# A change to a kernel

A Trainium2 kernel in Tile. Each change is traced through the code before it is run; then its result is given, and at the end why.

## The inputs

From the reference program:

~~~python
kernel_name = 'mk_recurrent_d1_jaxref_r4_dee1c3'
_drawn_inputs = setup_inputs
def setup_inputs(seed: int=0):
    np.random.seed(seed)
    _w = jnp.asarray
    def _L0_attn_setup():
        import jax, jax.numpy as jnp
        import numpy as np
        B, S, H = (4, 512, 512)
        key = jax.random.key(seed)
        k1, k2, k3 = jax.random.split(key, 3)
        xav_qkv = float(np.sqrt(6.0 / (H + 3 * H)))
        xav_out = float(np.sqrt(6.0 / (H + H)))
        return {'hidden_states': jax.random.normal(k1, (B, S, H), dtype=jnp.float32), 'w_qkv': jax.random.uniform(k2, (3 * H, H), minval=-xav_qkv, maxval=xav_qkv, dtype=jnp.float32), 'b_qkv': jnp.zeros((3 * H,), dtype=jnp.float32), 'w_out': jax.random.uniform(k3, (H, H), minval=-xav_out, maxval=xav_out, dtype=jnp.float32), 'b_out': jnp.zeros((H,), dtype=jnp.float32)}
    _L0_attn_in = _L0_attn_setup()
    def _L0_ffn_setup():
        import jax, jax.numpy as jnp
        import numpy as np
        TOP_K = 2
        EPS = 1e-06
        key = jax.random.key(seed)
        ks = jax.random.split(key, 5)
        B, S, D, E = (4, 512, 512, 8)
        sd = 1.0 / np.sqrt(D)
        return {'x': jax.random.normal(ks[0], (B, S, D), jnp.float32), 'router_w': jax.random.normal(ks[1], (D, E), jnp.float32) * sd, 'router_b': jnp.zeros((E,), jnp.float32), 'expert_w': jax.random.normal(ks[2], (E, D, D), jnp.float32) * sd, 'expert_b': jnp.zeros((E, D), jnp.float32), 'proj_w': jax.random.normal(ks[3], (D, D), jnp.float32) * sd, 'proj_b': jnp.zeros((D,), jnp.float32), 'norm_w': jnp.ones((D,), jnp.float32)}
    _L0_ffn_in = _L0_ffn_setup()
    _d = {'L0_attn_hidden_states': _L0_attn_in['hidden_states'], 'L0_attn_w_qkv': _L0_attn_in['w_qkv'], 'L0_attn_b_qkv': _L0_attn_in['b_qkv'], 'L0_attn_w_out': _L0_attn_in['w_out'], 'L0_attn_b_out': _L0_attn_in['b_out'], 'L0_ffn_router_w': _L0_ffn_in['router_w'], 'L0_ffn_router_b': _L0_ffn_in['router_b'], 'L0_ffn_expert_w': _L0_ffn_in['expert_w'], 'L0_ffn_expert_b': _L0_ffn_in['expert_b'], 'L0_ffn_proj_w': _L0_ffn_in['proj_w'], 'L0_ffn_proj_b': _L0_ffn_in['proj_b'], 'L0_ffn_norm_w': _L0_ffn_in['norm_w']}
    _x0 = _d['L0_attn_hidden_states']
    _d['L0_attn_hidden_states'] = jax.random.normal(jax.random.fold_in(jax.random.key(seed), 1), (2, 1024, 512), dtype=_x0.dtype)
    del _x0
    return _d
def setup_inputs(seed=0):
    import zlib
    import numpy as np
    out = dict(_drawn_inputs(seed))
    spreads = {'L0_attn_b_qkv': (0.0, 0.1),
     'L0_attn_b_out': (0.0, 0.1),
     'L0_ffn_router_b': (0.0, 0.446),
     'L0_ffn_expert_b': (0.0, 0.8),
     'L0_ffn_proj_b': (0.0, 0.387),
     'L0_ffn_norm_w': (1.0, 0.2)}
    factors = {}
    for name, (base, spread) in spreads.items():
        noise = np.random.default_rng([zlib.crc32(name.encode()), seed]).standard_normal(out[name].shape)
        drawn = base * np.exp(spread * noise) if base else spread * noise
        out[name] = jnp.asarray(drawn.astype(out[name].dtype))
    for name, factor in factors.items():
        out[name] = (out[name] * factor).astype(out[name].dtype)
    return out
~~~

## The kernel

This version passes the check below.

~~~python
import math
from contextlib import ExitStack
import concourse.bass as bass
import concourse.tile as tile
from concourse import mybir
from concourse.bass import ds, ts
from concourse.masks import make_identity
from concourse._compat import with_exitstack
FP = mybir.dt.float32
BF = mybir.dt.bfloat16
I32 = mybir.dt.int32
AF = mybir.ActivationFunctionType
ALU = mybir.AluOpType
AX = mybir.AxisListType
ENG = mybir.EngineType
PSUM = bass.MemoryType.PSUM
DRAM = bass.MemoryType.DRAM
P = 128
LN_EPS = 1e-5
RMS_EPS = 1e-6
LOWEST = -3.0e38
@with_exitstack
def kernel_body(
    ctx: ExitStack,
    tc: tile.TileContext,
    hidden: bass.AP,
    w_qkvT: bass.AP,
    b_qkv: bass.AP,
    w_outT: bass.AP,
    b_out: bass.AP,
    router_w: bass.AP,
    router_b: bass.AP,
    expert_w: bass.AP,
    expert_b: bass.AP,
    proj_w: bass.AP,
    proj_b: bass.AP,
    norm_w: bass.AP,
    out: bass.AP,
):
    nc = tc.nc
    B, S, H = hidden.shape
    E = router_w.shape[1]
    KC = H // P
    NTOK = B * S
    NT = NTOK // P
    ST = S // P
    G = 4
    SH = S // 512
    NS = 2 * NT + E - 1
    NSP = NS + 1
    scale = 1.0 / math.sqrt(H)
    x_d = hidden.rearrange("b (t p) h -> p (b t) h", p=P)
    out_d = out.rearrange("b (t p) h -> p (b t) h", p=P)
    const = ctx.enter_context(tc.tile_pool(name="const", bufs=1))
    keep = ctx.enter_context(tc.tile_pool(name="keep", bufs=1))
    dram = ctx.enter_context(tc.tile_pool(name="dram", bufs=1, space=DRAM))
    ps_big = ctx.enter_context(tc.tile_pool(name="ps_big", bufs=2, space=PSUM))
    ps_mm = ctx.enter_context(tc.tile_pool(name="ps_mm", bufs=4, space=PSUM))
    def pool(name, bufs=1, side="left"):
        guard = tc.tile_pool(name=name, bufs=bufs, side=side, reuse_waits="tile")
        return guard, guard.__enter__()
    def close(guard):
        guard.__exit__(None, None, None)
    free = set()
    def traced():
        return nc.cur_bb.bb.instructions
    def keep_order():
        last = {}
        for ins in traced():
            if ins.name in free:
                continue
            if ins.engine in last:
                tc.add_manual_dep(
                    ins,
                    last[ins.engine],
                    mybir.DependencyInfo(
                        mybir.DependencyClass.NoSync, mybir.DependencyReason.DATA
                    ),
                    reason="written order",
                )
            last[ins.engine] = ins.name
    pe, dve, act, gps, sp = nc.tensor, nc.vector, nc.scalar, nc.gpsimd, nc.sync
    QP = P // 4
    def spread(eng, z, rows):
        f = rows.shape[1] // 4
        for q in range(4):
            eng.dma_start(
                z[ts(q, QP)], rows[:, ts(q, f)].rearrange("(i a) f -> a i f", a=QP)
            )
    def turn(dst, z):
        dve.transpose(
            dst.rearrange("p j (i a) -> p i j a", a=QP), z.rearrange("p i (j b) -> p i j b", b=QP)
        )
    def in_turn(a):
        return a.rearrange("p (q j b) -> p j q b", q=4, b=QP)
    def own(a):
        return a.rearrange("p (j q b) -> p j q b", q=4, b=QP)
    xnT = [keep.tile([P, KC, S], FP, tag=f"xnT{b}", name=f"xnT{b}") for b in range(B)]
    vo = [keep.tile([P, ST, H], FP, tag=f"vo{b}", name=f"vo{b}") for b in range(B)]
    wqk = keep.tile([P, KC, H], FP, name="wqk")
    q0 = keep.tile([P, KC, S], FP, name="q0")
    wqkT = q0.rearrange("p c (n f) -> p (c n) f", f=H)
    xn_d = dram.tile([NTOK, H], FP, name="xn_d")
    ho_d = dram.tile([NS * P, H], FP, name="ho_d")
    raw_guard, raw = pool("raw", side="right")
    ln_guard, ln = pool("ln")
    E1 = E + 1
    HH = H // 2
    rwvo = ln.tile([P, KC, H + E1], FP, name="rwvo")
    rw = rwvo[:, :, HH : HH + E1]
    halves = ((0, HH), (HH + E1, HH))
    x = {}
    def load_x(t):
        x[t] = ln.tile([P, H], FP, tag="x", name=f"x{t}", bufs=8)
        sp.dma_start(x[t], x_d[:, t, :])
    wv_in = raw.tile([P, KC, H], FP, name="wv_in")
    wZ = [raw.tile([P, H // QP, P], FP, tag=f"wZ{i}", name=f"wZ{i}") for i in range(2)]
    wo = raw.tile([P, KC, H], FP, name="wo")
    bqkv = const.tile([P, 3, KC], FP, name="bqkv")
    bqk = const.tile([P, 2, KC], FP, name="bqk")
    for c in range(KC):
        sp.dma_start(wv_in[:, c, :], w_qkvT[ts(c, P), ts(2, H)])
    for n in range(2):
        act.dma_start(
            wo[:, :, ts(n, HH)], w_outT[:, ts(n, HH)].rearrange("(c p) h -> p c h", p=P)
        )
    act.dma_start(bqkv, b_qkv.rearrange("p (i c) -> p i c", i=3))
    act.dma_start(rw[:, :, 0:E], router_w.rearrange("(c p) e -> p c e", p=P))
    for t in range(2):
        load_x(t)
    spread(sp, wZ[0], w_qkvT[:, ts(0, H)])
    for t in range(2, 4):
        load_x(t)
    spread(sp, wZ[1], w_qkvT[:, ts(1, H)])
    for t in range(4, 8):
        load_x(t)
    ident = const.tile([P, P], FP, name="ident")
    make_identity(nc, ident)
    for q in range(4):
        for j in range(KC):
            gps.tensor_copy(bqk[ts(q, QP), :, j], bqkv[ts(j, QP), 0:2, q])
    ln_eps = const.tile([P, 1], FP, name="ln_eps")
    gps.memset(ln_eps, LN_EPS)
    rms_eps = const.tile([P, 1], FP, name="rms_eps")
    gps.memset(rms_eps, RMS_EPS)
    order = const.tile([P, E], FP, name="order")
    for e in range(E):
        gps.memset(order[:, e : e + 1], float(E - e))
    ones = const.tile([P, P], FP, name="ones")
    gps.memset(ones, 1.0)
    rb = const.tile([P, E1], FP, name="rb")
    act.dma_start(rb[:, 0:E], router_b.partition_broadcast(P))
    bo = const.tile([P, H], FP, name="bo")
    act.dma_start(bo, b_out.partition_broadcast(P))
    mv = const.tile([P, NT, 2], FP, name="mv")
    std = const.tile([P, NT], FP, name="std")
    rstd = const.tile([P, NT], FP, name="rstd")
    lg1 = const.tile([P, NT, E1], FP, name="lg1")
    lg = lg1[:, :, 0:E]
    ssq = const.tile([P, NT], FP, name="ssq")
    rms = const.tile([P, NT], FP, name="rms")
    rrms = const.tile([P, NT], FP, name="rrms")
    u = const.tile([P, KC], FP, name="u")
    csc = const.tile([P, NT], FP, name="csc")
    wgt = const.tile([P, 2, NT], FP, name="wgt")
    posi = const.tile([P, 2, NT], I32, name="posi")
    tok = const.tile([P, NSP], I32, name="tok")
    esl = const.tile([P, NSP], I32, name="esl")
    upper = const.tile([P, P], FP, name="upper")
    gps.memset(upper, 1.0)
    gps.affine_select(
        out=upper, in_=upper, pattern=[[1, P]], base=0, channel_multiplier=-1,
        compare_op=ALU.is_gt, fill=0.0,
    )
    iota = const.tile([P, P], FP, name="iota")
    gps.iota(
        iota, [[1, P]], base=0, channel_multiplier=0, allow_small_or_imprecise_dtypes=True
    )
    tpart = const.tile([P, 2, NT, 2], FP, name="tpart")
    gps.iota(
        tpart[:, :, :, 0], [[0, 2], [1, NT]], base=0, channel_multiplier=0,
        allow_small_or_imprecise_dtypes=True,
    )
    gps.iota(
        tpart[:, :, :, 1], [[0, 2], [0, NT]], base=0, channel_multiplier=1,
        allow_small_or_imprecise_dtypes=True,
    )
    carry = const.tile([P, E, NT], FP, name="carry")
    gps.memset(carry, 1.0)
    gps.memset(carry[:, :, 0:1], 0.0)
    def turn_w(dst, i):
        for r in range(KC):
            turn(dst[:, :, ts(r, P)], wZ[i][:, ts(r, 4), :])
    def weighted(w_, bias, name):
        s_ = raw.tile([P, H], FP, tag="s", name=name, bufs=3)
        for c in range(KC):
            b_ = bias[:, c : c + 1]
            if c:
                dve.scalar_tensor_tensor(s_, w_[:, c, :], b_, s_, ALU.mult, ALU.add)
            else:
                dve.tensor_scalar(s_, w_[:, c, :], b_, None, ALU.mult)
        return s_
    def columns(s_, name):
        ps = ps_mm.tile([P, 512], FP, tag="mm", name=name)
        for c in range(KC):
            pe.matmul(
                ps[:, c : c + 1], lhsT=s_[:, ts(c, P)], rhs=ones[:, 0:1], start=True, stop=True
            )
        return ps[:, 0:KC]
    def norm(g):
        gs = ts(g, 2)
        for t in (2 * g, 2 * g + 1):
            st = ln.tile([P, 6], FP, tag="bnst", name=f"bnst{t}", bufs=4)
            dve.bn_stats(st, x[t])
            dve.bn_aggr(mv[:, t, :], st)
        act.activation(
            std[:, gs], mv[:, gs, 1:2].rearrange("p t o -> p (t o)"), AF.Sqrt, bias=ln_eps
        )
        dve.reciprocal(rstd[:, gs], std[:, gs])
        for t in (2 * g, 2 * g + 1):
            xn = ln.tile([P, H], FP, tag="xn", name=f"xn{t}", bufs=3)
            dve.tensor_scalar(
                in_turn(xn), own(x[t]), mv[:, t, 0:1], rstd[:, t : t + 1],
                ALU.subtract, ALU.mult,
            )
            sp.dma_start(xn_d[ts(t, P), :], xn)
        for t in (2 * g, 2 * g + 1):
            xz[t] = ln.tile([P, 4, P], FP, tag="xz", name=f"xz{t}", bufs=4)
            spread(sp, xz[t], xn_d[ts(t, P), :])
        for t in (2 * g + 8, 2 * g + 9):
            if t < NT:
                load_x(t)
    xz = {}
    def turn_x(t):
        turn(xnT[t // ST][:, :, ts(t % ST, P)], xz.pop(t))
    wvT = raw.tile([P, KC, H], FP, name="wvT")
    for c in range(KC):
        ps = ps_mm.tile([P, 512], FP, tag="mm", name=f"wvt{c}").rearrange(
            "p (o f) -> p o f", o=KC
        )
        for oc in range(KC):
            pe.transpose(ps[:, oc, :], wv_in[:, c, ts(oc, P)], ident)
        if c % 2:
            act.copy(wvT[:, :, ts(c, P)], ps)
        else:
            dve.tensor_copy(wvT[:, :, ts(c, P)], ps)
    for n, (at_, size) in enumerate(halves):
        for hc in range(KC):
            ps = ps_mm.tile([P, 512], FP, tag="mm", name=f"pvo{hc}_{n}")
            for c in range(KC):
                pe.matmul(
                    ps[:, :size],
                    lhsT=wvT[:, c, ts(hc, P)],
                    rhs=wo[:, c, ts(n, HH)],
                    start=(c == 0),
                    stop=(c == KC - 1),
                )
            act.copy(rwvo[:, hc, at_ : at_ + size], ps[:, :size])
            if (n, hc) == (0, 0):
                norm(0)
                turn_w(wqkT[:, 0:KC], 0)
                sq_ = weighted(wqkT[:, 0:KC], bqk[:, 1], "sq")
            if (n, hc) == (1, 0):
                norm(1)
                turn_x(0)
                turn_x(1)
    dve.tensor_copy(rw[:, :, E], columns(sq_, "pw"))
    turn_w(wqkT[:, KC:], 1)
    sk_ = weighted(wqkT[:, KC:], bqk[:, 0], "sk")
    for t in range(NT):
        if t % 2 == 0 and t + 4 < NT:
            norm(t // 2 + 2)
        if t + 2 < NT:
            turn_x(t + 2)
        pv = ps_big.tile([P, 2, 512], FP, tag="big", name=f"pv{t}")
        for n, cols in enumerate((ds(0, HH + E1), ds(HH + E1, HH))):
            for c in range(KC):
                pe.matmul(
                    pv[:, n, : HH + E1 * (1 - n)],
                    lhsT=xnT[t // ST][:, c, ts(t % ST, P)],
                    rhs=rwvo[:, c, cols],
                    start=(c == 0),
                    stop=(c == KC - 1),
                )
        dst = vo[t // ST][:, t % ST, :].rearrange("p (n f) -> p n f", n=2)
        act.copy(dst, pv[:, :, 0:HH])
        if t == 0:
            bb = raw.tile([P, KC], FP, name="bb")
            dve.tensor_tensor(bb, bqkv[:, 0, :], bqkv[:, 1, :], ALU.mult)
            pbb = ps_mm.tile([P, 512], FP, tag="mm", name="pbb")
            pe.matmul(pbb[:, 0:KC], lhsT=ones, rhs=bb, start=True, stop=True)
            dve.tensor_reduce(rb[:, E:E1], pbb[:, 0:KC], AX.X, ALU.add)
        dve.tensor_tensor(lg1[:, t, :], pv[:, 0, HH : HH + E1], rb, ALU.add)
        if t == 3:
            dve.tensor_copy(u, columns(sk_, "pu"))
            vb = weighted(wo, bqkv[:, 2], "vb")
            pvb = ps_mm.tile([P, 512], FP, tag="mm", name="pvb")
        if t == 6:
            pe.matmul(pvb, lhsT=ones, rhs=vb, start=True, stop=True)
            dve.tensor_tensor(bo, pvb, bo, ALU.add)
            close(raw_guard)
            ew_guard, ewp = pool("ew", side="right")
            ew = ewp.tile([P, E, KC, H], FP, name="ew")
        if t == 12:
            for e in range(E):
                sp.dma_start(ew[:, e], expert_w[e].rearrange("(c p) f -> p c f", p=P))
    close(ln_guard)
    eb_guard, ebp = pool("eb", side="right")
    eb = ebp.tile([P, E, H], FP, name="eb")
    sp.dma_start(eb, expert_b.partition_broadcast(P))
    def queries(b, qT, oc):
        ps = ps_big.tile([P, SH, 512], FP, tag="big", name=f"pq{b}_{oc}")
        for half in range(SH):
            for c in range(KC):
                pe.matmul(
                    ps[:, half, :],
                    lhsT=wqk[:, c, ts(oc, P)],
                    rhs=xnT[b][:, c, ts(half, 512)],
                    start=(c == 0),
                    stop=(c == KC - 1),
                )
        act.activation(
            qT[:, oc, :], ps.rearrange("p a f -> p (a f)"), AF.Identity, bias=u[:, oc : oc + 1]
        )
    def product(hc):
        ps = ps_mm.tile([P, 512], FP, tag="mm", name=f"pqk{hc}")
        for c in range(KC):
            pe.matmul(
                ps,
                lhsT=wqkT[:, c, ts(hc, P)],
                rhs=wqkT[:, KC + c, :],
                start=(c == 0),
                stop=(c == KC - 1),
            )
        act.copy(wqk[:, hc, :], ps)
    rt_guard, rt = pool("rt")
    def bc(a):
        return a.unsqueeze(2).to_broadcast([P, NT, E])
    hot = rt.tile([P, 2, NT, E], FP, name="hot")
    def first_max(src, n):
        m = rt.tile([P, NT], FP, name=f"m{n}")
        dve.tensor_reduce(m, src, AX.X, ALU.max)
        key = rt.tile([P, NT, E], FP, name=f"key{n}")
        dve.tensor_tensor(key, src, bc(m), ALU.is_equal)
        dve.tensor_tensor(
            key, key, order.unsqueeze(1).to_broadcast([P, NT, E]), ALU.mult
        )
        km = rt.tile([P, NT], FP, name=f"km{n}")
        dve.tensor_reduce(km, key, AX.X, ALU.max)
        dve.tensor_tensor(hot[:, n], key, bc(km), ALU.is_equal)
        return m
    m1 = first_max(lg, 0)
    rest = rt.tile([P, NT, E], FP, name="rest")
    dve.scalar_tensor_tensor(rest, hot[:, 0], LOWEST, lg, ALU.mult, ALU.add)
    m2 = first_max(rest, 1)
    ex = rt.tile([P, NT], FP, name="ex")
    dve.tensor_tensor(ex, m2, m1, ALU.subtract)
    act.activation(ex, ex, AF.Exp)
    both = rt.tile([P, E, NT], FP, name="both")
    dve.tensor_tensor(both.rearrange("p e t -> p t e"), hot[:, 0], hot[:, 1], ALU.add)
    upto = rt.tile([P, E, NT], FP, name="upto")
    def flat(a):
        return a.rearrange("p a b -> p (a b)")
    dve.tensor_tensor_scan(flat(upto), flat(carry), flat(both), 0.0, ALU.mult, ALU.add)
    before = rt.tile([P, E, NT], FP, name="before")
    dve.tensor_tensor(before, upto, both, ALU.subtract)
    product(0)
    product(1)
    pk = ps_mm.tile([P, 512], FP, tag="mm", name="pk")
    pe.matmul(pk[:, 0:E], lhsT=ones, rhs=upto[:, :, NT - 1], start=True, stop=True)
    pr_ = ps_mm.tile([P, 512], FP, tag="mm", name="prank")
    pe.matmul(pr_[:, : E * NT], lhsT=upper, rhs=flat(both), start=True, stop=False)
    pe.matmul(pr_[:, : E * NT], lhsT=ones, rhs=flat(before), start=False, stop=True)
    cnt = rt.tile([P, E], I32, name="cnt")
    dve.tensor_scalar(cnt, pk[:, 0:E], float(P - 1), None, ALU.add)
    dve.tensor_scalar(cnt, cnt, 7, None, ALU.logical_shift_right)
    nsl = rt.tile([P, E], FP, name="nsl")
    dve.tensor_copy(nsl, cnt)
    end = rt.tile([P, E], FP, name="end")
    dve.tensor_tensor_scan(end, ones[:, 0:E], nsl, 0.0, ALU.mult, ALU.add)
    first = rt.tile([P, E], FP, name="first")
    dve.tensor_tensor(first, end, nsl, ALU.subtract)
    dve.tensor_scalar(first, first, float(P), None, ALU.mult)
    row = rt.tile([P, E, NT], FP, name="row")
    dve.tensor_tensor(
        row,
        pr_[:, : E * NT].rearrange("p (e t) -> p e t", e=E),
        first.unsqueeze(2).to_broadcast([P, E, NT]),
        ALU.add,
    )
    for n in range(2):
        dve.tensor_tensor(
            hot[:, n], hot[:, n], row.rearrange("p e t -> p t e"), ALU.mult
        )
    pos = rt.tile([P, 2, NT], FP, name="pos")
    dve.tensor_reduce(pos, hot, AX.X, ALU.add)
    dve.tensor_copy(posi, pos)
    loi = rt.tile([P, 2, NT], I32, name="loi")
    dve.tensor_scalar(loi, posi, P - 1, None, ALU.bitwise_and)
    lo = rt.tile([P, 2, NT], FP, name="lo")
    dve.tensor_copy(lo, loi)
    hi = rt.tile([P, 2, NT], FP, name="hi")
    dve.tensor_tensor(hi, pos, lo, ALU.subtract)
    dve.tensor_scalar(hi, hi, 1.0 / P, None, ALU.mult)
    tsel = rt.tile([P, 2 * NT, 2, NSP], BF, name="tsel")
    hsel = rt.tile([P, 2 * NT, NSP], BF, name="hsel")
    dve.tensor_tensor(
        hsel,
        iota[:, 0:NSP].unsqueeze(1).to_broadcast([P, 2 * NT, NSP]),
        flat(hi).unsqueeze(2).to_broadcast([P, 2 * NT, NSP]),
        ALU.is_equal,
    )
    tp = tpart.rearrange("p n t k -> p (n t) k")
    for k in range(2):
        dve.tensor_tensor(
            tsel[:, :, k, :],
            hsel,
            tp[:, :, k].unsqueeze(2).to_broadcast([P, 2 * NT, NSP]),
            ALU.mult,
        )
    product(2)
    product(3)
    queries(0, q0, 0)
    pt_ = ps_mm.tile([P, 512], FP, tag="mm", name="ptok")
    LG = 8
    for g in range(2 * NT // LG):
        lsel = rt.tile([P, LG, P], BF, tag="lsel", name=f"lsel{g}", bufs=4)
        dve.tensor_tensor(
            lsel,
            iota.unsqueeze(1).to_broadcast([P, LG, P]),
            flat(lo)[:, ts(g, LG)].unsqueeze(2).to_broadcast([P, LG, P]),
            ALU.is_equal,
        )
        for j in range(LG):
            i = g * LG + j
            pe.matmul(
                pt_[:, : 2 * NSP],
                lhsT=lsel[:, j, :],
                rhs=tsel[:, i].rearrange("p k s -> p (k s)"),
                start=(i == 0),
                stop=(i == 2 * NT - 1),
            )
    tk = rt.tile([P, 2, NSP], FP, name="tk")
    dve.tensor_copy(tk.rearrange("p k s -> p (k s)"), pt_[:, : 2 * NSP])
    dve.scalar_tensor_tensor(
        tok, tk[:, 0, :], float(P), tk[:, 1, :], ALU.mult, ALU.add
    )
    past = rt.tile([P, NSP, E], FP, name="past")
    dve.tensor_tensor(
        past,
        iota[:, 0:NSP].unsqueeze(2).to_broadcast([P, NSP, E]),
        end.unsqueeze(1).to_broadcast([P, NSP, E]),
        ALU.is_ge,
    )
    npast = rt.tile([P, NSP], FP, name="npast")
    dve.tensor_reduce(npast, past, AX.X, ALU.add)
    dve.tensor_scalar(esl, npast, float(E - 1), None, ALU.min)
    den2 = rt.tile([P, NT], FP, name="den2")
    dve.tensor_scalar(den2, ex, 1.0, None, ALU.add)
    dve.reciprocal(wgt[:, 0], den2)
    dve.tensor_tensor(wgt[:, 1], ex, wgt[:, 0], ALU.mult)
    dve.tensor_scalar(csc, lg1[:, :, E], scale, None, ALU.mult)
    close(rt_guard)
    for oc in range(1, KC):
        queries(0, q0, oc)
    mo_guard, mo = pool("mo", bufs=3)
    LR = 8
    regs, xg, xs_d, sz, gT = {}, {}, {}, {}, {}
    def expert_of(s):
        if s % LR == 0:
            n = min(LR, NS - s)
            was = len(traced())
            _, got = nc.values_load_multi_w_load_instructions(
                esl[0:1, s : s + n],
                engines=(ENG.PE, ENG.DVE),
                min_val=0,
                max_val=E - 1,
                skip_runtime_bounds_check_because="a count of comparisons, held below E",
            )
            regs.update({s + i: r for i, r in enumerate(got)})
            free.update(ins.name for ins in traced()[was:])
        return regs.pop(s)
    def gather(s):
        xg[s] = mo.tile([P, H], FP, tag="xg", name=f"xg{s}")
        gps.indirect_dma_start(
            out=xg[s],
            out_offset=None,
            in_=xn_d,
            in_offset=bass.IndirectOffsetOnAxis(ap=tok[:, s : s + 1], axis=0),
        )
    def put(s):
        xs_d[s] = dram.tile([P, H], FP, tag="xs_d", name=f"xs_d{s}", bufs=4)
        sp.dma_start(xs_d[s], xg.pop(s))
    def take(s):
        sz[s] = mo.tile([P, 4, P], FP, tag="sz", name=f"sz{s}")
        spread(sp, sz[s], xs_d.pop(s))
    def turn_s(s):
        gT[s] = mo.tile([P, KC, P], FP, tag="gT", name=f"gT{s}", bufs=2)
        turn(gT[s], sz.pop(s))
    def expert(s):
        r = expert_of(s)
        ph = ps_mm.tile([P, 512], FP, tag="mm", name=f"ph{s}")
        g_ = gT.pop(s)
        for c in range(KC):
            pe.matmul(
                ph,
                lhsT=g_[:, c, :],
                rhs=ew[:, ds(r, 1), c, :].rearrange("p e f -> p (e f)"),
                start=(c == 0),
                stop=(c == KC - 1),
            )
        h = mo.tile([P, H], FP, tag="h", name=f"h{s}")
        dve.tensor_tensor(
            h, ph, eb[:, ds(r, 1), :].rearrange("p e f -> p (e f)"), ALU.add
        )
        act.activation(h, h, AF.Silu)
        act.dma_start(ho_d[ts(s, P), :], h)
    steps = ((gather, 4), (put, 3), (take, 2), (turn_s, 1), (expert, 0))
    def pipeline(steps, i, n):
        for step, lead in steps:
            if 0 <= i + lead < n:
                step(i + lead)
    for s in range(-steps[0][1], NS):
        pipeline(steps, s, NS)
    close(mo_guard)
    close(eb_guard)
    close(ew_guard)
    q1_guard, q1p = pool("q1")
    q1 = q1p.tile([P, KC, S], FP, name="q1")
    qT = (q0, q1)
    at_guard, at = pool("at", bufs=2)
    cm_guard, cm = pool("cm", bufs=2)
    pw = cm.tile([P, KC, H], FP, name="pw", bufs=1)
    pb = cm.tile([P, H], FP, name="pb", bufs=1)
    nw = cm.tile([P, H], FP, name="nw", bufs=1)
    hg, cs_d, cz, ct, xr, y = {}, {}, {}, {}, {}, {}
    pr_d, pz, pT, rden, base = {}, {}, {}, {}, {}
    def fetch(t):
        hg[t] = []
        for n in range(2):
            g_ = cm.tile([P, H], FP, tag=f"hg{n}", name=f"hg{n}_{t}")
            gps.indirect_dma_start(
                out=g_,
                out_offset=None,
                in_=ho_d,
                in_offset=bass.IndirectOffsetOnAxis(ap=posi[:, n, t : t + 1], axis=0),
            )
            hg[t].append(g_)
    def combine(t):
        a_, b_ = hg.pop(t)
        act.activation(a_, a_, AF.Copy, scale=wgt[:, 0, t : t + 1])
        cb = cm.tile([P, H], FP, tag="cb", name=f"cb{t}")
        dve.scalar_tensor_tensor(cb, b_, wgt[:, 1, t : t + 1], a_, ALU.mult, ALU.add)
        cs_d[t] = dram.tile([P, H], FP, tag="cs_d", name=f"cs_d{t}", bufs=4)
        sp.dma_start(cs_d[t], cb)
    def take_c(t):
        xr[t] = cm.tile([P, H], FP, tag="xr", name=f"xr{t}")
        sp.dma_start(xr[t], xn_d[ts(t, P), :])
        cz[t] = cm.tile([P, 4, P], FP, tag="cz", name=f"cz{t}")
        spread(sp, cz[t], cs_d.pop(t))
    def turn_c(t):
        ct[t] = cm.tile([P, KC, P], FP, tag="ct", name=f"ct{t}")
        turn(ct[t], cz.pop(t))
        gps.tensor_tensor(in_turn(xr[t]), in_turn(xr[t]), own(pb), ALU.add)
    def project(t):
        po = ps_mm.tile([P, 512], FP, tag="mm", name=f"po{t}")
        c_ = ct.pop(t)
        for c in range(KC):
            pe.matmul(
                po, lhsT=c_[:, c, :], rhs=pw[:, c, :], start=(c == 0), stop=(c == KC - 1)
            )
        y[t] = cm.tile([P, H], FP, tag="y", name=f"y{t}", bufs=5)
        dve.tensor_tensor(own(y[t]), own(po), in_turn(xr.pop(t)), ALU.add)
        sq = cm.tile([P, H], FP, tag="sq", name=f"sq{t}", bufs=1)
        act.activation(sq, y[t], AF.Square, accum_out=ssq[:, t : t + 1])
    def gates(ts_):
        g_ = ds(ts_[0], len(ts_))
        act.activation(rms[:, g_], ssq[:, g_], AF.Sqrt, bias=rms_eps, scale=1.0 / H)
        dve.reciprocal(rrms[:, g_], rms[:, g_])
        for t in ts_:
            base[t] = cm.tile([P, H], FP, tag="base", name=f"base{t}", bufs=3)
            sp.dma_start(base[t], x_d[:, t, :])
            dve.scalar_tensor_tensor(y[t], y[t], rrms[:, t : t + 1], nw, ALU.mult, ALU.mult)
            act.activation(y[t], y[t], AF.Silu)
            bg = cm.tile([P, H], FP, tag="bg", name=f"bg{t}", bufs=1)
            gps.tensor_tensor(bg, bo, y[t], ALU.mult)
            gps.tensor_tensor(base[t], base[t], bg, ALU.add)
    def scores(t):
        b, qt = divmod(t, ST)
        sc = ps_big.tile([P, SH, 512], FP, tag="big", name=f"sc{t}")
        for half in range(SH):
            for c in range(KC):
                pe.matmul(
                    sc[:, half, :],
                    lhsT=qT[b][:, c, ts(qt, P)],
                    rhs=xnT[b][:, c, ts(half, 512)],
                    start=(c == 0),
                    stop=(c == KC - 1),
                )
        fl = sc.rearrange("p a f -> p (a f)")
        nm = at.tile([P, 1], FP, tag="nm", name=f"nm{t}")
        dve.tensor_reduce(nm, fl, AX.X, ALU.max)
        ct_ = csc[:, t : t + 1]
        dve.tensor_scalar(nm, nm, -scale, ct_, ALU.mult, ALU.subtract)
        dve.tensor_tensor(nm, nm, ct_, ALU.add)
        pr = at.tile([P, S], FP, tag="pr", name=f"pr{t}")
        den = at.tile([P, 1], FP, tag="den", name=f"den{t}")
        act.activation(in_turn(pr), own(fl), AF.Exp, bias=nm, scale=scale, accum_out=den)
        pr_d[t] = dram.tile([P, S], FP, tag="pr_d", name=f"pr_d{t}", bufs=3)
        sp.dma_start(pr_d[t], pr)
        rden[t] = at.tile([P, 1], FP, tag="rden", name=f"rden{t}", bufs=3)
        dve.reciprocal(rden[t], den)
    def take_p(t):
        pz[t] = at.tile([P, 4, 2 * P], FP, tag="pz", name=f"pz{t}")
        spread(sp, pz[t], pr_d.pop(t))
    def turn_p(t):
        pT[t] = at.tile([P, ST, P], FP, tag="pT", name=f"pT{t}")
        turn(pT[t], pz.pop(t))
    def attend(t, parts):
        b, qt = divmod(t, ST)
        p_, g_, x_, r_ = pT.pop(t), y.pop(t), base.pop(t), rden.pop(t)
        o = at.tile([P, H], FP, tag="o", name=f"o{t}")
        w_ = H // parts
        for n in range(parts):
            po = ps_mm.tile([P, 512], FP, tag="mm", name=f"so{t}_{n}")
            for kt in range(ST):
                pe.matmul(
                    po[:, :w_],
                    lhsT=p_[:, kt, :],
                    rhs=vo[b][:, kt, ts(n, w_)],
                    start=(kt == 0),
                    stop=(kt == ST - 1),
                )
            o_ = o[:, ts(n, w_)]
            dve.scalar_tensor_tensor(
                o_, po[:, :w_], r_, g_[:, ts(n, w_)], ALU.mult, ALU.mult
            )
            dve.tensor_tensor(o_, o_, x_[:, ts(n, w_)], ALU.add)
            sp.dma_start(out_d[:, t, ts(n, w_)], o_)
    def both_of(step, k):
        for t in (2 * k, 2 * k + 1):
            if t < NT:
                step(t)
    sp.dma_start(pb, proj_b.partition_broadcast(P))
    sp.dma_start(nw, norm_w.partition_broadcast(P))
    for q in range(4):
        sp.dma_start(pw[ts(q, QP)], proj_w[ts(q, P), :].rearrange("(j b) f -> b j f", b=QP))
    both_of(fetch, 0)
    scores(0)
    both_of(combine, 0)
    take_p(0)
    both_of(take_c, 0)
    both_of(fetch, 1)
    for t in range(NT):
        k, odd = divmod(t, 2)
        turn_p(t)
        if odd:
            both_of(turn_c, k + 1)
        elif t:
            gates((t, t + 1))
        if t + 1 < NT:
            scores(t + 1)
            take_p(t + 1)
        if t < KC:
            queries(1, q1, t)
        if t == 0:
            both_of(turn_c, 0)
            both_of(project, 0)
            gates((0, 1))
        if odd:
            both_of(project, k + 1)
            both_of(fetch, k + 2)
        else:
            both_of(combine, k + 1)
            both_of(take_c, k + 1)
        attend(t, 2 if t == NT - 1 else 1)
    for guard in (cm_guard, at_guard, q1_guard):
        close(guard)
    keep_order()
_INS = [
    "L0_attn_hidden_states",
    "L0_attn_w_qkv",
    "L0_attn_b_qkv",
    "L0_attn_w_out",
    "L0_attn_b_out",
    "L0_ffn_router_w",
    "L0_ffn_router_b",
    "L0_ffn_expert_w",
    "L0_ffn_expert_b",
    "L0_ffn_proj_w",
    "L0_ffn_proj_b",
    "L0_ffn_norm_w",
]
def kernel(**inputs):
    import numpy as _np
    import concourse.bacc as _bacc
    import concourse.tile as _tile
    from concourse import mybir as _mybir
    from concourse.bass_utils import run_bass_kernel_spmd as _run
    laid = {n: _np.asarray(inputs[n]) for n in _INS}
    laid["L0_attn_w_qkv"] = laid["L0_attn_w_qkv"].T
    laid["L0_attn_w_out"] = laid["L0_attn_w_out"].T
    laid["L0_attn_b_qkv"] = laid["L0_attn_b_qkv"].reshape(-1, 128).T
    nc = _bacc.Bacc("TRN2", target_bir_lowering=False, num_devices=1)
    arrays, args = {}, []
    for name in _INS:
        a = _np.ascontiguousarray(laid[name])
        arrays[f"in_{name}_dram"] = a
        args.append(
            nc.dram_tensor(
                f"in_{name}_dram", a.shape, _mybir.dt.from_np(a.dtype), kind="ExternalInput"
            ).ap()
        )
    shape = inputs["L0_attn_hidden_states"].shape
    args.append(
        nc.dram_tensor(
            "out_0_dram", shape, _mybir.dt.from_np(_np.dtype("float32")), kind="ExternalOutput"
        ).ap()
    )
    with _tile.TileContext(nc) as tc:
        kernel_body(tc, *args)
    r = _run(nc, [arrays], core_ids=[0])
    return r.results[0]["out_0_dram"]
~~~

## The check

Each version is built for the chip and then run in the instruction-level simulator with its race detector on. The run must end, and the outputs must be finite and agree with the reference within bounds. A version can fail by a data race, a semaphore race, a deadlock, NaN or inf, wrong values, a read of memory that it has not written, or a refusal by the build. The simulator fills memory that was never written with NaN and refuses most reads of bytes that still belong to an earlier tile. Tile gives a tile its slot at its first write; tiles of one tag take their slots in the order in which the code first writes them, while other ready work may be reordered; a deadlock over slots is found when the kernel is built. The race detector takes semaphore waits and drains, with what follows from them, as order. Queue order serves between TensorE's matmuls and transposes, except in the row-tile case below; on another engine it does not order a compute instruction's write after an earlier compute instruction's read, whatever the distance. It also counts as data races, when nothing orders them, two engines on one PSUM bank and 32-partition quadrant, reads included; two matmuls from different row tiles of one tiling mode into one bank and quadrant; and two Pool instructions in which different Q7 cores both read or both write the same 16 partitions, the cores being counted from each operand's start partition. A wait on an engine's compute instruction covers its earlier compute instructions. Most reads of SBUF or PSUM bytes last written under another tensor's name are refused, padding included.

## Change 1, to the kernel above

~~~diff
--- before.py
+++ after.py
@@ -81,16 +81,25 @@
             last[ins.engine] = ins.name
     pe, dve, act, gps, sp = nc.tensor, nc.vector, nc.scalar, nc.gpsimd, nc.sync
     QP = P // 4
+    def put(d, rows):
+        sp.dma_start(d.rearrange("q p f -> p q f"), rows.rearrange("p (q f) -> p q f", q=4))
+    def take(z, d):
+        sp.dma_start(z.rearrange("p i f -> p (i f)"), d.rearrange("q (a i) f -> (q a) (i f)", i=4))
+    def turn(dst, z):
+        dve.transpose(
+            dst.rearrange("p j (a i) -> p i j a", a=QP), z.rearrange("p i (j b) -> p i j b", b=QP)
+        )
     def spread(eng, z, rows):
-        f = rows.shape[1] // 4
         for q in range(4):
             eng.dma_start(
-                z[ts(q, QP)], rows[:, ts(q, f)].rearrange("(i a) f -> a i f", a=QP)
-            )
-    def turn(dst, z):
-        dve.transpose(
-            dst.rearrange("p j (i a) -> p i j a", a=QP), z.rearrange("p i (j b) -> p i j b", b=QP)
-        )
+                z[ts(q, QP)], rows[:, ts(q, P)].rearrange("(i a) f -> a i f", a=QP)
+            )
+    def turn_w(dst, z):
+        for r in range(KC):
+            dve.transpose(
+                dst[:, :, ts(r, P)].rearrange("p j (i a) -> p i j a", a=QP),
+                z[:, ts(r, 4), :].rearrange("p i (j b) -> p i j b", b=QP),
+            )
     def in_turn(a):
         return a.rearrange("p (q j b) -> p j q b", q=4, b=QP)
     def own(a):
@@ -118,20 +127,21 @@
     wo = raw.tile([P, KC, H], FP, name="wo")
     bqkv = const.tile([P, 3, KC], FP, name="bqkv")
     bqk = const.tile([P, 2, KC], FP, name="bqk")
+    def load_wo(n):
+        act.dma_start(
+            wo[:, :, ts(n, HH)], w_outT[:, ts(n, HH)].rearrange("(c p) h -> p c h", p=P)
+        )
+    load_wo(0)
+    act.dma_start(bqkv, b_qkv.rearrange("p (i c) -> p i c", i=3))
+    act.dma_start(rw[:, :, 0:E], router_w.rearrange("(c p) e -> p c e", p=P))
     for c in range(KC):
         sp.dma_start(wv_in[:, c, :], w_qkvT[ts(c, P), ts(2, H)])
-    for n in range(2):
-        act.dma_start(
-            wo[:, :, ts(n, HH)], w_outT[:, ts(n, HH)].rearrange("(c p) h -> p c h", p=P)
-        )
-    act.dma_start(bqkv, b_qkv.rearrange("p (i c) -> p i c", i=3))
-    act.dma_start(rw[:, :, 0:E], router_w.rearrange("(c p) e -> p c e", p=P))
     for t in range(2):
         load_x(t)
-    spread(sp, wZ[0], w_qkvT[:, ts(0, H)])
+    load_wo(1)
     for t in range(2, 4):
         load_x(t)
-    spread(sp, wZ[1], w_qkvT[:, ts(1, H)])
+    spread(sp, wZ[0], w_qkvT[:, ts(0, H)])
     for t in range(4, 8):
         load_x(t)
     ident = const.tile([P, P], FP, name="ident")
@@ -149,9 +159,9 @@
     ones = const.tile([P, P], FP, name="ones")
     gps.memset(ones, 1.0)
     rb = const.tile([P, E1], FP, name="rb")
-    act.dma_start(rb[:, 0:E], router_b.partition_broadcast(P))
+    gps.dma_start(rb[:, 0:E], router_b.partition_broadcast(P))
     bo = const.tile([P, H], FP, name="bo")
-    act.dma_start(bo, b_out.partition_broadcast(P))
+    gps.dma_start(bo, b_out.partition_broadcast(P))
     mv = const.tile([P, NT, 2], FP, name="mv")
     std = const.tile([P, NT], FP, name="std")
     rstd = const.tile([P, NT], FP, name="rstd")
@@ -188,9 +198,6 @@
     carry = const.tile([P, E, NT], FP, name="carry")
     gps.memset(carry, 1.0)
     gps.memset(carry[:, :, 0:1], 0.0)
-    def turn_w(dst, i):
-        for r in range(KC):
-            turn(dst[:, :, ts(r, P)], wZ[i][:, ts(r, 4), :])
     def weighted(w_, bias, name):
         s_ = raw.tile([P, H], FP, tag="s", name=name, bufs=3)
         for c in range(KC):
@@ -207,6 +214,7 @@
                 ps[:, c : c + 1], lhsT=s_[:, ts(c, P)], rhs=ones[:, 0:1], start=True, stop=True
             )
         return ps[:, 0:KC]
+    DIRECT = 4
     def norm(g):
         gs = ts(g, 2)
         for t in (2 * g, 2 * g + 1):
@@ -218,21 +226,40 @@
         )
         dve.reciprocal(rstd[:, gs], std[:, gs])
         for t in (2 * g, 2 * g + 1):
-            xn = ln.tile([P, H], FP, tag="xn", name=f"xn{t}", bufs=3)
+            xn = ln.tile([P, H], FP, tag="xn", name=f"xn{t}", bufs=5)
             dve.tensor_scalar(
                 in_turn(xn), own(x[t]), mv[:, t, 0:1], rstd[:, t : t + 1],
                 ALU.subtract, ALU.mult,
             )
-            sp.dma_start(xn_d[ts(t, P), :], xn)
+            xn_[t] = xn
+            if t < DIRECT:
+                xw[t] = raw.tile([P, H], FP, tag="xw", name=f"xw{t}", bufs=DIRECT)
+                dve.tensor_scalar(
+                    xw[t], x[t], mv[:, t, 0:1], rstd[:, t : t + 1], ALU.subtract, ALU.mult
+                )
         for t in (2 * g, 2 * g + 1):
-            xz[t] = ln.tile([P, 4, P], FP, tag="xz", name=f"xz{t}", bufs=4)
-            spread(sp, xz[t], xn_d[ts(t, P), :])
+            if t >= DIRECT:
+                xs = dram.tile([4, P, P], FP, tag="xn_s", name=f"xn_s{t}", bufs=4)
+                put(xs, xn_[t])
+                xz[t] = ln.tile([P, 4, P], FP, tag="xz", name=f"xz{t}", bufs=4)
+                take(xz[t], xs)
+        for t in (2 * g, 2 * g + 1):
+            sp.dma_start(xn_d[ts(t, P), :], xn_[t])
         for t in (2 * g + 8, 2 * g + 9):
             if t < NT:
                 load_x(t)
-    xz = {}
+    xz, xn_, xw = {}, {}, {}
     def turn_x(t):
-        turn(xnT[t // ST][:, :, ts(t % ST, P)], xz.pop(t))
+        dst = xnT[t // ST][:, :, ts(t % ST, P)]
+        if t >= DIRECT:
+            turn(dst, xz.pop(t))
+            return
+        ps = ps_mm.tile([P, 512], FP, tag="mm", name=f"xt{t}").rearrange(
+            "p (j f) -> p j f", j=KC
+        )
+        for j in range(KC):
+            pe.transpose(ps[:, j, :], xw[t][:, ts(j, P)], ident)
+        dve.tensor_copy(dst, ps)
     wvT = raw.tile([P, KC, H], FP, name="wvT")
     for c in range(KC):
         ps = ps_mm.tile([P, 512], FP, tag="mm", name=f"wvt{c}").rearrange(
@@ -240,10 +267,7 @@
         )
         for oc in range(KC):
             pe.transpose(ps[:, oc, :], wv_in[:, c, ts(oc, P)], ident)
-        if c % 2:
-            act.copy(wvT[:, :, ts(c, P)], ps)
-        else:
-            dve.tensor_copy(wvT[:, :, ts(c, P)], ps)
+        dve.tensor_copy(wvT[:, :, ts(c, P)], ps)
     for n, (at_, size) in enumerate(halves):
         for hc in range(KC):
             ps = ps_mm.tile([P, 512], FP, tag="mm", name=f"pvo{hc}_{n}")
@@ -258,15 +282,18 @@
             act.copy(rwvo[:, hc, at_ : at_ + size], ps[:, :size])
             if (n, hc) == (0, 0):
                 norm(0)
-                turn_w(wqkT[:, 0:KC], 0)
+            if (n, hc) == (0, 2):
+                norm(1)
+                turn_w(wqkT[:, 0:KC], wZ[0])
                 sq_ = weighted(wqkT[:, 0:KC], bqk[:, 1], "sq")
-            if (n, hc) == (1, 0):
-                norm(1)
-                turn_x(0)
-                turn_x(1)
+                bb = raw.tile([P, KC], FP, name="bb")
+                dve.tensor_tensor(bb, bqkv[:, 0, :], bqkv[:, 1, :], ALU.mult)
+    pbb = ps_mm.tile([P, 512], FP, tag="mm", name="pbb")
+    pe.matmul(pbb[:, 0:KC], lhsT=ones, rhs=bb, start=True, stop=True)
+    dve.tensor_reduce(rb[:, E:E1], pbb[:, 0:KC], AX.X, ALU.add)
+    turn_x(0)
+    turn_x(1)
     dve.tensor_copy(rw[:, :, E], columns(sq_, "pw"))
-    turn_w(wqkT[:, KC:], 1)
-    sk_ = weighted(wqkT[:, KC:], bqk[:, 0], "sk")
     for t in range(NT):
         if t % 2 == 0 and t + 4 < NT:
             norm(t // 2 + 2)
@@ -284,18 +311,17 @@
                 )
         dst = vo[t // ST][:, t % ST, :].rearrange("p (n f) -> p n f", n=2)
         act.copy(dst, pv[:, :, 0:HH])
-        if t == 0:
-            bb = raw.tile([P, KC], FP, name="bb")
-            dve.tensor_tensor(bb, bqkv[:, 0, :], bqkv[:, 1, :], ALU.mult)
-            pbb = ps_mm.tile([P, 512], FP, tag="mm", name="pbb")
-            pe.matmul(pbb[:, 0:KC], lhsT=ones, rhs=bb, start=True, stop=True)
-            dve.tensor_reduce(rb[:, E:E1], pbb[:, 0:KC], AX.X, ALU.add)
         dve.tensor_tensor(lg1[:, t, :], pv[:, 0, HH : HH + E1], rb, ALU.add)
-        if t == 3:
+        if t == 2:
+            spread(sp, wZ[1], w_qkvT[:, ts(1, H)])
+        if t == 5:
+            turn_w(wqkT[:, KC:], wZ[1])
+            sk_ = weighted(wqkT[:, KC:], bqk[:, 0], "sk")
+        if t == 7:
             dve.tensor_copy(u, columns(sk_, "pu"))
             vb = weighted(wo, bqkv[:, 2], "vb")
             pvb = ps_mm.tile([P, 512], FP, tag="mm", name="pvb")
-        if t == 6:
+        if t == 9:
             pe.matmul(pvb, lhsT=ones, rhs=vb, start=True, stop=True)
             dve.tensor_tensor(bo, pvb, bo, ALU.add)
             close(raw_guard)
@@ -463,9 +489,11 @@
     close(rt_guard)
     for oc in range(1, KC):
         queries(0, q0, oc)
+    pw_guard, pwp = pool("pw")
+    pw = pwp.tile([P, KC, H], FP, name="pw")
     mo_guard, mo = pool("mo", bufs=3)
     LR = 8
-    regs, xg, xs_d, sz, gT = {}, {}, {}, {}, {}
+    regs, xg, xs, sz, gT = {}, {}, {}, {}, {}
     def expert_of(s):
         if s % LR == 0:
             n = min(LR, NS - s)
@@ -488,12 +516,12 @@
             in_=xn_d,
             in_offset=bass.IndirectOffsetOnAxis(ap=tok[:, s : s + 1], axis=0),
         )
-    def put(s):
-        xs_d[s] = dram.tile([P, H], FP, tag="xs_d", name=f"xs_d{s}", bufs=4)
-        sp.dma_start(xs_d[s], xg.pop(s))
-    def take(s):
+    def put_s(s):
+        xs[s] = dram.tile([4, P, P], FP, tag="xs", name=f"xs{s}", bufs=4)
+        put(xs[s], xg.pop(s))
+    def take_s(s):
         sz[s] = mo.tile([P, 4, P], FP, tag="sz", name=f"sz{s}")
-        spread(sp, sz[s], xs_d.pop(s))
+        take(sz[s], xs.pop(s))
     def turn_s(s):
         gT[s] = mo.tile([P, KC, P], FP, tag="gT", name=f"gT{s}", bufs=2)
         turn(gT[s], sz.pop(s))
@@ -515,13 +543,18 @@
         )
         act.activation(h, h, AF.Silu)
         act.dma_start(ho_d[ts(s, P), :], h)
-    steps = ((gather, 4), (put, 3), (take, 2), (turn_s, 1), (expert, 0))
+    steps = ((gather, 4), (put_s, 3), (take_s, 2), (turn_s, 1), (expert, 0))
     def pipeline(steps, i, n):
         for step, lead in steps:
             if 0 <= i + lead < n:
                 step(i + lead)
     for s in range(-steps[0][1], NS):
         pipeline(steps, s, NS)
+        if s == LR:
+            for q in range(4):
+                sp.dma_start(
+                    pw[ts(q, QP)], proj_w[ts(q, P), :].rearrange("(j b) f -> b j f", b=QP)
+                )
     close(mo_guard)
     close(eb_guard)
     close(ew_guard)
@@ -530,11 +563,10 @@
     qT = (q0, q1)
     at_guard, at = pool("at", bufs=2)
     cm_guard, cm = pool("cm", bufs=2)
-    pw = cm.tile([P, KC, H], FP, name="pw", bufs=1)
     pb = cm.tile([P, H], FP, name="pb", bufs=1)
     nw = cm.tile([P, H], FP, name="nw", bufs=1)
-    hg, cs_d, cz, ct, xr, y = {}, {}, {}, {}, {}, {}
-    pr_d, pz, pT, rden, base = {}, {}, {}, {}, {}
+    hg, cs, cz, ct, xr, y = {}, {}, {}, {}, {}, {}
+    ps_, pz, pT, rden, base = {}, {}, {}, {}, {}
     def fetch(t):
         hg[t] = []
         for n in range(2):
@@ -551,13 +583,13 @@
         act.activation(a_, a_, AF.Copy, scale=wgt[:, 0, t : t + 1])
         cb = cm.tile([P, H], FP, tag="cb", name=f"cb{t}")
         dve.scalar_tensor_tensor(cb, b_, wgt[:, 1, t : t + 1], a_, ALU.mult, ALU.add)
-        cs_d[t] = dram.tile([P, H], FP, tag="cs_d", name=f"cs_d{t}", bufs=4)
-        sp.dma_start(cs_d[t], cb)
+        cs[t] = dram.tile([4, P, P], FP, tag="cs", name=f"cs{t}", bufs=4)
+        put(cs[t], cb)
     def take_c(t):
         xr[t] = cm.tile([P, H], FP, tag="xr", name=f"xr{t}")
         sp.dma_start(xr[t], xn_d[ts(t, P), :])
         cz[t] = cm.tile([P, 4, P], FP, tag="cz", name=f"cz{t}")
-        spread(sp, cz[t], cs_d.pop(t))
+        take(cz[t], cs.pop(t))
     def turn_c(t):
         ct[t] = cm.tile([P, KC, P], FP, tag="ct", name=f"ct{t}")
         turn(ct[t], cz.pop(t))
@@ -606,13 +638,13 @@
         pr = at.tile([P, S], FP, tag="pr", name=f"pr{t}")
         den = at.tile([P, 1], FP, tag="den", name=f"den{t}")
         act.activation(in_turn(pr), own(fl), AF.Exp, bias=nm, scale=scale, accum_out=den)
-        pr_d[t] = dram.tile([P, S], FP, tag="pr_d", name=f"pr_d{t}", bufs=3)
-        sp.dma_start(pr_d[t], pr)
+        ps_[t] = dram.tile([4, P, 2 * P], FP, tag="ps", name=f"ps{t}", bufs=3)
+        put(ps_[t], pr)
         rden[t] = at.tile([P, 1], FP, tag="rden", name=f"rden{t}", bufs=3)
         dve.reciprocal(rden[t], den)
     def take_p(t):
         pz[t] = at.tile([P, 4, 2 * P], FP, tag="pz", name=f"pz{t}")
-        spread(sp, pz[t], pr_d.pop(t))
+        take(pz[t], ps_.pop(t))
     def turn_p(t):
         pT[t] = at.tile([P, ST, P], FP, tag="pT", name=f"pT{t}")
         turn(pT[t], pz.pop(t))
@@ -641,14 +673,12 @@
         for t in (2 * k, 2 * k + 1):
             if t < NT:
                 step(t)
+    both_of(fetch, 0)
+    scores(0)
+    take_p(0)
     sp.dma_start(pb, proj_b.partition_broadcast(P))
     sp.dma_start(nw, norm_w.partition_broadcast(P))
-    for q in range(4):
-        sp.dma_start(pw[ts(q, QP)], proj_w[ts(q, P), :].rearrange("(j b) f -> b j f", b=QP))
-    both_of(fetch, 0)
-    scores(0)
     both_of(combine, 0)
-    take_p(0)
     both_of(take_c, 0)
     both_of(fetch, 1)
     for t in range(NT):
@@ -657,7 +687,9 @@
         if odd:
             both_of(turn_c, k + 1)
         elif t:
+            both_of(combine, k + 1)
             gates((t, t + 1))
+            both_of(take_c, k + 1)
         if t + 1 < NT:
             scores(t + 1)
             take_p(t + 1)
@@ -666,15 +698,14 @@
         if t == 0:
             both_of(turn_c, 0)
             both_of(project, 0)
+            both_of(combine, 1)
             gates((0, 1))
+            both_of(take_c, 1)
         if odd:
             both_of(project, k + 1)
             both_of(fetch, k + 2)
-        else:
-            both_of(combine, k + 1)
-            both_of(take_c, k + 1)
         attend(t, 2 if t == NT - 1 else 1)
-    for guard in (cm_guard, at_guard, q1_guard):
+    for guard in (cm_guard, at_guard, q1_guard, pw_guard):
         close(guard)
     keep_order()
 _INS = [
~~~

### Trace

1. The diff in order.
   - Helpers: `put`, `take` and a re-indexed `turn`; `spread` fixes f at P; `turn_w` keeps the old block order.
   - Loads: `load_wo` is split, `wZ[0]` is later, and `rb` and `bo` load on the Pool queue.
   - `norm`: `xn` bufs 5, new tag `xw` (raw, 4), DRAM tag `xn_s` [4,128,128] (4).
   - `turn_x`: tiles 0..3 go through PE into a `mm` bank.
   - `wvT`: all copies go to DVE.
   - `norm(1)`, `turn_w`, `bb`, `pbb` and `turn_x(0/1)` move. `wZ[1]`, `sk`, `vb` and `pvb` move to t=2, 5, 7, 9; `raw` closes at 9.
   - `pw` gets its own pool, open during the expert phase.
   - `xs`, `cs` and `ps` replace the row-major DRAM tiles.
   - The last phase reorders `combine`, `gates`, `take_c` and the loads of `pb` and `nw`.

2. Does the new layout still give a transpose? `put` stores d[q,p,f] = rows[p, 128q+f]. `take` groups `q (a i) f -> (q a) (i f)`: the a step is 4F, and 32 of them make 128F, the q step, so the merge is exact. It gives z[32q+a, i, f] = rows[4a+i, 128q+f]. `dve.transpose` works per 32×32 block, so out[32q+b, i, j, a] = z[32q+a, i, 32j+b]. The output view `p j (a i) -> p i j a` places it at dst[32q+b, j, 4a+i] = rows[4a+i, 128q+32j+b]. The column is the token number, as before. With `in_turn`, position 128q+32j+b holds feature 128j+32q+b, so dst[p,j] is feature 128j+p. For `pr`, F=256 and j runs to 8: the same algebra holds.

3. The output of `turn` now has innermost step 4 in SBUF. Elements are 4 bytes, partitions come from dim 0, and there are three free dims (i step 1, j step 128 or S, a step 4). That is an ordinary pattern, inside the row: 4·31+3 = 127.

4. Are weights mixed with the new order? `spread` stores (i a) with i=16 for `wZ`, and `turn_w` reads `z[:, ts(r, 4), :]` with the output `(i a)`. Row index 128r+32i+a is kept. Consistent.

5. Direct tiles: `xw[t]` is natural order, so `pe.transpose(ps[:, j, :], ...)` gives ps[p,j,f] = xw[f,128j+p], equal to step 2. Four fp32 transposes fill 2 KiB, one bank, never accumulating; `dve.tensor_copy` then evacuates it. `xw0..3` are written in norm(0) and norm(1), before turn_x(0..3). Tags `mm` stay serial: `wvt`, `pvo`, `pbb`, `xt0`, `xt1`, `pw` are each read before four more follow. `pvb` gets its slot at its write at t=9; no `mm` tile intervenes.

6. Slots in the first phase. norm(4) runs at t=4 and writes `xz8` over `xz4`, popped at t=2; `xz9` over `xz5`, popped at t=3. `xn_s` is read inside the same `norm`. `xn` is last read inside it too. `load_x(8)` reuses `x0` after both of its `tensor_scalar` reads. Last trip: norm(7) at t=10, turn_x(15) at t=13. No access is written after the write that needs its slot, so `keep_order` makes no cycle.

7. First readers of moved writes. `rb[:, E:E1]` is written before the t loop, `rb[:, 0:E]` by the Pool DMA; `lg1` reads both later. `rw[:, :, E]` comes from `columns(sq_)` before pv0. `wo` half 1 is loaded before pvo n=1. `wZ[1]` is loaded at t=2 and turned at t=5; `sk` feeds `u` at t=7; `vb` needs `wo` and `bqkv`, still held. After t=9 nothing reads `raw`: `xw`, `bb`, `s` and `wZ` are finished. `ew` loads at t=12, after that release.

8. Pool-queue DMAs: `rb` and `bo` are fp32 to fp32 into SBUF, legal on that queue. Tile's semaphores order them before the DVE uses.

9. Space, first phase. `raw`: 8192·3 + 16384 + 6144 + 8192 for `xw` + `bb`, about 55.3 KB; `ln`: 8336+16384+10240+8192+128 = 43280. With keep 90112 and const near 8 KB this is about 197 KB, below about 212,800 bytes. With `ew` and `ln`: 90112+8064+43280+65536 = 206992. Fits.

10. Space, expert phase, the tight place. keep: 32768+32768+8192+16384 = 90112. `ew` 65536, `eb` 16384. `mo`: 6144+6144+4096+6144 = 22528. `pw` 8192. Sum 202752. const, with each tile generously rounded up to 128 bytes: sixteen small tiles 2048, five of 512 bytes 2560, `bo` 2048, `lg1` 640, `tok`, `esl` and `tpart` 768: at most 8064. Total at most 210816. The Trainium skill's SBUF page gives 224 KiB less 16 KiB of scratch, about 208 KiB = 212992 bytes. At least about 2,000 bytes remain; it fits, narrowly. The final phase adds q1 16384, about 28.2 KB of `at` and 48 KB of `cm` plus `pw`, with `ew` and `eb` gone: lower.

11. `pw` lifetime. Opened after `rt` closes, written by four DMAs at s=8, read by `project`. Its pool lies below `mo`, then below `q1`; the closing order cm, at, q1, pw is last-in first-out. The four `ts(q, QP)` writes cover all 128 partitions. The bytes were `rt`'s, whose accessors all precede it in the code.

12. Expert pipeline at step i: gather(i+4) needs `xg`(i+1), put at i-2; take_s(i+2) needs `sz`(i-1), turned at i-2; turn_s(i+1) needs `gT`(i-1), used at i-1. Closed, to the last s=38.

13. Final phase. Before the loop: fetch 0,1; combine 0,1; take_c 0,1; fetch 2,3 over freed `hg`. t=0: turn_c and project 0,1, combine 2,3, gates(0,1), take_c 2,3: `xr2` over `xr0`, consumed by project(0). t=1: turn_c and project 2,3, fetch 4,5 over combined `hg2,3`. t=2: combine 4,5; gates(2,3) with `base3` over `base0`, read in attend(0); take_c 4,5. t=3: `y5` over `y0`, released at attend(0). t=14: combine and take_c for 16,17 fall outside NT; gates(14,15) uses `y` from t=13. Each tile is combined exactly once. `pb` and `nw` load before turn_c(0) and gates. `pz` (2) and `pT` (2) turn over as the code reads them.

14. Does a moved instruction read another engine's memory unordered? Every new transfer goes through a Tile tile, DRAM ones included, so its waits are generated; the PSUM page's collision rule is met because `xt` is read by DVE only after PE's transposes through that dependency. Python names: `put` and `take` are not rebound, and `xs` in `norm` is local.

15. Forecast: no fault was found. The riskiest new access is the `turn`/`take` pair with token 4a+i, closed by `p j (a i) -> p i j a`; next is the space margin of at least about 2,000 bytes with `pw` beside `ew`, `eb` and `mo`. A pass is expected.

Verdict before the run: it passes the check (chance of passing: 85 in 100).

### Result

The version passed the check. It also gave the right result on a Trainium2 chip.

## Why change 1 passed

A near version deadlocked:

~~~text
DeadlockException: Deadlock detected!
Tile xw2_257 (needed by I-258, InstTensorScalarPtr from kernel.py::236) is waiting for a slot of tag 'xw' of pool 'ln' (bufs=2); all of that tag's slots are held by xw0_223, xw1_227.
If the tiles on a line above must be live at the same time, raise bufs= for their tag or give some of them another tag.
  line 751, in kernel: with _tile.TileContext(nc) as tc:
~~~

From that version to this one:

~~~diff
--- before.py
+++ after.py
@@ -215,4 +215,5 @@
             )
         return ps[:, 0:KC]
+    DIRECT = 4
     def norm(g):
         gs = ts(g, 2)
@@ -226,5 +227,5 @@
         dve.reciprocal(rstd[:, gs], std[:, gs])
         for t in (2 * g, 2 * g + 1):
-            xn = ln.tile([P, H], FP, tag="xn", name=f"xn{t}", bufs=6)
+            xn = ln.tile([P, H], FP, tag="xn", name=f"xn{t}", bufs=5)
             dve.tensor_scalar(
                 in_turn(xn), own(x[t]), mv[:, t, 0:1], rstd[:, t : t + 1],
@@ -233,5 +234,5 @@
             xn_[t] = xn
             if t < DIRECT:
-                xw[t] = ln.tile([P, H], FP, tag="xw", name=f"xw{t}", bufs=2)
+                xw[t] = raw.tile([P, H], FP, tag="xw", name=f"xw{t}", bufs=DIRECT)
                 dve.tensor_scalar(
                     xw[t], x[t], mv[:, t, 0:1], rstd[:, t : t + 1], ALU.subtract, ALU.mult
@@ -249,5 +250,4 @@
                 load_x(t)
     xz, xn_, xw = {}, {}, {}
-    DIRECT = 4
     def turn_x(t):
         dst = xnT[t // ST][:, :, ts(t % ST, P)]
~~~

The easiest place to break was `xw`. `norm(0)` runs at `(n, hc) == (0, 0)` and `norm(1)` at `(0, 2)`, so `xw0` to `xw3` are all written before `turn_x(0)`, which stands after the whole `pvo` loop. Four tiles are therefore live at once, and `bufs=DIRECT` with `DIRECT = 4` gives each a slot.

The near version had `tag="xw", ... bufs=2` in `ln`. Its message says `xw2_257`, needed by `I-258`, waits while `xw0_223` and `xw1_227` hold both slots. The holders are freed only by the transposes in `turn_x(0)` and `turn_x(1)`. On PE these stand behind the `pbb` matmul, which reads `bb`; DVE writes `bb` after the blocked `tensor_scalar`, and `keep_order` holds the written order. That closes the cycle as the code gives it; the message names the waiting tile with its instruction, the tag and the holders, not the rest of the cycle.

The deciding rule is from the code and the message: the slots of a tag must cover the tiles written before the first one's last reader, where that reader, like those of the other holders, stands behind the blocked write. The build found the deadlock, so no program reached a chip. Moving the tag to `raw` also holds, since `raw` closes at t=9, after `turn_x(3)` at t=1.

The trace in hindsight. The forecast was right. Step 5 came nearest: "`xw0..3` are written in norm(0) and norm(1), before turn_x(0..3)". With the four slots of step 1 that closes the deadlock, though the trace never set the slots of `xw` against its live tiles, and step 6 covered `x`, `xn`, `xn_s` and `xz` but not `xw`. Step 15 ranked the transposed layout and the space margin as riskiest instead.

Recounted: `raw` 55296 bytes without `bb`, `ln` about 43280, `const` at most 8064, expert phase at most 210816, margin at least about 2,000; the turnover in steps 6, 12 and 13 holds.

The result settles two doubts: the build accepted the space, and the token order 4a+i gave right values, on the chip too.

To carry over. When a change keeps tiles of one tag for a consumer that is written later, count how many are first written before the first one's last read, and compare that with `bufs`; check also that the releasing instruction does not stand behind the blocked write in the engines' written order.
